# A change to a kernel

A Trainium2 kernel in raw Bass. Each change is traced through the code before it is run; then its result is given, and at the end why.

## The inputs

From the reference program:

~~~python
kernel_name = 'mk_early_fusion_d1_tok_img256_r4_c775e1'
~~~

The reference program's inputs, by name, type and shape:

~~~text
x: float32 [16, 1, 96, 96]
txt: float32 [16, 128, 64]
L0_tok_conv_w: float32 [4, 1, 2, 2]
L0_tok_conv_b: float32 [4]
L0_tok_wq: float32 [64, 64]
L0_tok_bq: float32 [64]
L0_tok_wk: float32 [64, 64]
L0_tok_bk: float32 [64]
L0_tok_wv: float32 [64, 64]
L0_tok_bv: float32 [64]
L0_tok_wo: float32 [64, 64]
L0_tok_bo: float32 [64]
L0_attn_base_phases: float32 [2048, 64]
L0_attn_Wk1: float32 [64, 64]
L0_attn_bk1: float32 [64]
L0_attn_Wk2: float32 [64, 32]
L0_attn_bk2: float32 [32]
L0_attn_Wq1: float32 [64, 64]
L0_attn_bq1: float32 [64]
L0_attn_Wq2: float32 [64, 32]
L0_attn_bq2: float32 [32]
L0_attn_Wvc: float32 [64, 64]
L0_attn_bvc: float32 [64]
L0_attn_Wvp: float32 [64, 64]
L0_attn_bvp: float32 [64]
L0_attn_Wg1: float32 [64, 16]
L0_attn_bg1: float32 [16]
L0_attn_Wg2: float32 [16, 2]
L0_attn_bg2: float32 [2]
L0_attn_ln_g: float32 [64]
L0_attn_ln_b: float32 [64]
L0_attn_Wo: float32 [64, 64]
L0_attn_bo: float32 [64]
L0_ffn_Wg: float32 [64, 8]
L0_ffn_bg: float32 [8]
L0_ffn_W1: float32 [8, 64, 256]
L0_ffn_b1: float32 [8, 256]
L0_ffn_W2: float32 [8, 256, 64]
L0_ffn_b2: float32 [8, 64]
~~~

## The kernel

This version passes the check below. Parts that the changes do not touch are left out, as marked.

~~~python
from contextlib import ExitStack
import numpy as np
import concourse.bass as bass
from concourse import mybir
F32 = mybir.dt.float32
F32R = mybir.dt.float32r
ACT = mybir.ActivationFunctionType
ALU = mybir.AluOpType
AX = mybir.AxisListType
B, IMG, D, TXT = 16, 96, 64, 128
CH = 4
PATCH = (IMG // 2) ** 2 // D
SI = CH * PATCH
SC = SI // 2
L = SI + TXT
NP = B // 2
COLS = NP * L
NWIN = COLS // 128
GW = [3, 4, 4, 4, 2]
NG = len(GW)
# ... lines 21 to 26 stand in the diff
MEND = MOFF[2] + L - 256
TAIL = L - 256
EPS = 1e-5
WARM_UP = 6
CONV = [(0, 2), (2, 4), (4, 8)]
CONV_SET = [0, 0, 1, 1, 2, 2, 2, 2]
LAST_PAIR = [(GC[g] + 128 * GW[g] - 1) // L for g in range(NG)]
# ... lines 34 to 37 left out
ROUND = 1.5 * 2.0 ** 23
PI32 = 3.1415925
COL = {}
# ... lines 41 to 43 left out
    COL[_name] = (sum(n for _, n in COL.values()), _n)
# ... lines 45 to 53 left out
BANKS = {
    "qkv": [(0, 1)] * NP, "scores": [(2 + 2 * (b % 2),) for b in range(NP)], "mix": [(7,)] * NP,
    "tok_out": [(6,)] * NP, "hidden": [(2,)] * NP, "values": [(0,)] * NP, "content": [(1,)] * NP,
    "phases": [(4,)] * NP, "memory": [(2 + 2 * (b % 2),) for b in range(NP)], "recall": [(1,)] * NP,
# ... lines 58 to 64 stand in the diff
PAIR_AT = {
    "qkv": (0, 0), "scores": (1, 1), "exps": (1, 4.7), "probs_n": (2, 0.5), "probs_t": (2, 4.5),
    "mix": (3, 3), "tok_out": (4, 4), "hidden": (9, 8), "phases": (10, 7.5), "phase_abs": (11, 0.4),
# ... lines 68 to 75 left out
FIRST_AT = {
# ... lines 77 to 80 left out
LATER_AT = {
# ... lines 82 to 85 left out
EXPERT_AT = {
# ... lines 87 to 91 left out
EXPERTS = 28
LN1_SHIFT = [0, 0, 0, 0, 0]
SHIFT = [0, 1, 1, 1, 1]
def make_plan():
    plan = []
# ... lines 97 to 100 left out
    plan += [(0.5 + t // 2, 0.01, "taps", t) for t in range(6)]
    for b in range(NP):
        plan += [(slot + b, order, stage, b) for stage, (slot, order) in PAIR_AT.items()]
# ... lines 104 to 116 stand in the diff
                 w2_d, b2_d, sel_d, out):
    with ExitStack() as ctx:
        def sb(name, shape, dt=F32):
            return ctx.enter_context(nc.sbuf_tensor(name, shape, dt))
        def sem(name):
            return ctx.enter_context(nc.semaphore(name))
# ... lines 123 to 126 left out
        ident = sb("ident", [128, 128])
# ... lines 128 to 133 left out
        w1 = sb("w1", [128, E * HID])
        w2 = sb("w2", [128, 16, 64])
        b2 = sb("b2", [16, 128])
        minus_half = sb("minus_half", [128, 8])
        phase = sb("phase", [128, 2, L])
        turns = sb("turns", [128, L])
        turn_p = sb("turn_p", [128, 2, L])
        turn_n = sb("turn_n", [128, 2, L])
        arena = sb("arena", [128, 4, 1024])
        flat = arena[:, :, :].rearrange("p a b -> p (a b)")
# ... lines 144 to 165 stand in the diff
        xn = sb("xn", [128, 2, 512])
        xn2 = sb("xn2", [128, 2, 512])
        xt = sb("xt", [128, COLS])
# ... lines 169 to 176 left out
        wo_c = sb("wo_c", [128, 128])
        bo_b = sb("bo_b", [128, 64])
        shift = sb("shift", [128, 2])
        hid = sb("hid", [128, 2, 2, L])
        trig = sb("trig", [128, 2, COLS])
        vc = sb("vc", [128, NP, 384])
        cons = trig[:, 0, :]
        ones = sb("ones", [128, 2 * L])
# ... lines 185 to 194 left out
        lg = sb("lg", [128, 8, 8])
        eq = sb("eq", [128, 8, 8])
        k1 = sb("k1", [128, 2, 8, 8])
        k2 = sb("k2", [128, 2, 8, 8])
        top = sb("top", [128, 4, 8])
# ... lines 200 to 210 stand in the diff
                                          "txt", "ident", "mask", "w1", "w2", "b2", "diag")}
        S = {n: sem(n) for n in (
# ... lines 213 to 215 left out
            "zeros", "hid_mm", "hid_sb", "vp_mm", "vp_used", "vc_mm", "vc_sb", "ph_mm", "ph_sb",
            "ph_abs", "trig_sb", "cum_sb", "pos_sb", "reduced", "base_abs", "base_trig", "base_n", "consts",
# ... lines 218 to 230 stand in the diff
            return pix[:, v, tap, PATCH * (lo - 4 * v):PATCH * (hi - 4 * v)].rearrange("p (b s) -> p b s", s=PATCH)
        def col(name, i=0, lo=0, hi=128):
            c = COL[name][0] + i
            return cols[lo:hi, c:c + 1]
# ... lines 235 to 242 left out
        def blocks(ap, width=64):
            return ap.rearrange("p (k d) -> p k d", d=width)
        def spread(ap, n, width=64):
            return ap.unsqueeze(2).to_broadcast([128, n, width])
        def over(ap, n):
            return ap.unsqueeze(1).to_broadcast([128, n, ap.shape[-1]])
        def nb(g):
            return 2 * GW[g]
        def cut(g):
            return slice(GC[g], GC[g] + 128 * GW[g])
        def added(g, e):
            return (E - 1) * g + e
        def xt_steps(g):
            return [range(w, min(w + 2, GW[g])) for w in range(0, GW[g], 2)]
        XT_DONE = [sum(len(xt_steps(k)) for k in range(g + 1)) for g in range(NG)]
# ... lines 258 to 260 left out
        def _(sp):
# ... lines 262 to 268 left out
            for h in range(2):
# ... lines 270 to 273 left out
                sp.dma_start(gate_w[r, h, :], spl_cols("gate")[r, :]).then_inc(ld["diag"], 16)
            sp.dma_start(attw[:, :], attw_d).then_inc(ld["attw"], 16)
            sp.dma_start(mask[:, 0:MOFF[2]], const_d[:, 128:128 + MOFF[2]]).then_inc(ld["mask"], 16)
            sp.dma_start(mask[128 - TAIL:128, MOFF[2]:MEND], const_d[0:TAIL, 128 + MOFF[2]:128 + MEND])\
                .then_inc(ld["mask"], 16)
            sp.dma_start(mask[0:128 - TAIL, MOFF[2]:MEND], const_d[TAIL:128, 128 + MOFF[2]:128 + MEND])\
                .then_inc(ld["mask"], 16)
# ... lines 281 to 303 stand in the diff
                        sp.dma_start(dst.rearrange("(w p) d -> p w d", p=128), src).then_inc(S["stored"], 16)
            sp.wait_ge(S["stored"], 16 * 2 * NG)
        @block.gpsimd
        def _(pool):
            steps = [0]
            def link(ins):
                steps[0] += 1
                ins.then_inc(S["pchain"], 1)
                pool.wait_ge(S["pchain"], steps[0])
            link(pool.memset(ones[:, :], 1.0))
            pool.memset(ones[:, L:L + 1], 0.0).then_inc(S["consts"], 1)
            link(pool.memset(minus_half[:, :], -0.5))
            link(pool.memset(vc_w[:, :, :], 0.0))
# ... lines 317 to 327 stand in the diff
                                   minus_half[:, 0:nb(g)], ALU.pow).then_inc(rstd_ok[kind], 1)
            for stage, i in PLAN["pool"]:
# ... lines 330 to 344 left out
                elif stage == "streams":
                    pool.wait_ge(S["cum_sb"], i + 1)
                    link(pool.tensor_tensor(cum[:, i % 2, :, :], cum[:, i % 2, :, :], turn_n[:, :, :], ALU.mult))
                    pool.tensor_tensor(h0s[:, i, :], cum[:, i % 2, 0, :], cum[:, i % 2, 1, :],
                                       ALU.add).then_inc(S["pos_sb"], 1)
                elif stage == "ln2_stats":
# ... lines 351 to 363 stand in the diff
            act.dma_start(ident[:, :], const_d[:, 0:128]).then_inc(ld["ident"], 16)
            act.dma_start(rows[:, :], rows_d).then_inc(ld["rows"], 16)
            act.dma_start(phase[:, :, :], phase_d).then_inc(ld["phase"], 16)
# ... lines 367 to 369 left out
            def first_tap(s):
                lo, hi = CONV[s]
# ... lines 372 to 376 left out
            for stage, i in PLAN["act"]:
# ... lines 378 to 475 left out
                elif stage == "route_t":
                    act.wait_ge(S["route_d"], i + 1)
                    act.activation(tl[:, i, 0:nb(i)], dl[:, i, 0:nb(i)], ACT.Tanh, scale=0.5)\
                        .then_inc(S["route_t"], 1)
                elif stage == "bias_t":
# ... lines 481 to 507 stand in the diff
            steps = [0]
            def link(ins):
                steps[0] += 1
                ins.then_inc(S["vchain"], 1)
                dve.wait_ge(S["vchain"], steps[0])
            dve.wait_ge(ld["cols"], 16)
            dve.wait_ge(ld["pix0"], 16)
            def conv_tap(s, tap):
                lo, hi = CONV[s]
# ... lines 517 to 557 left out
            def pick(n, values, one_hot, best):
                link(dve.tensor_reduce(best, values, AX.X, ALU.max))
                link(dve.tensor_tensor(eq[:, 0:n, :], values, spread(best, n, 8), ALU.is_equal))
                link(dve.tensor_tensor(eq[:, 0:n, :], eq[:, 0:n, :], over(row("rank"), n), ALU.mult))
                link(dve.tensor_reduce(top[:, 3, 0:n], eq[:, 0:n, :], AX.X, ALU.max))
                link(dve.tensor_tensor(one_hot, eq[:, 0:n, :], spread(top[:, 3, 0:n], n, 8), ALU.is_equal))
            for stage, i in PLAN["dve"]:
# ... lines 565 to 678 left out
                elif stage == "attn_out":
# ... lines 680 to 683 left out
                    dve.tensor_tensor(blocks(ns[:, i % 2, 0:n]), blocks(ps[:, bank("attn_out", i), 0:n]), spread(rstd[:, 1, i, 0:nb(i)], nb(i)),
                                      ALU.mult).then_inc(S["h1_ps"], 1)
                    dve.wait_ge(S["h1_ps"], i + 1)
                    dve.tensor_tensor(res[:, cut(i)], ns[:, i % 2, 0:n], res[:, cut(i)], ALU.add).then_inc(S["h1_sb"], 1)
                elif stage == "ln3_stats":
# ... lines 689 to 745 stand in the diff
            reader = {}
            def take(bank, read_out, count):
                if bank in reader:
                    pe.wait_ge(*reader[bank])
                reader[bank] = (S[read_out], count)
# ... lines 751 to 754 left out
            for stage, i in PLAN["pe"]:
# ... lines 756 to 817 left out
                        take(bank(stage, i, s), "xt2_sb" if second else "xt_sb", XT_DONE[i] - len(xt_steps(i)) + s + 1)
# ... lines 819 to 918 left out
                elif stage == "route":
                    pe.wait_ge(S["xt2_sb"], XT_DONE[i])
                    take(bank("route", i), "lg_sb", i + 1)
                    for w in range(GW[i]):
                        c = GC[i] + 128 * w
                        ins = pe.matmul(ps[:, bank("route", i), 16 * w:16 * w + 16], xt[:, c:c + 128], diag(gate_w),
# ... lines 925 to 932 stand in the diff
                    pe.wait_ge(S["centre"], 1)
                    pe.wait_ge(S["fold_in"], 1)
                    take(bank("fold", i), "bo_b", 1)
                    pe.matmul(ps[:, bank("fold", i), 0:128], centre[:, :], wo_g[:, :], start=True, stop=True)
                    pe.matmul(ps[:, bank("fold", i), 128:192], ln_b[:, :], attw[0:64, 128:192], start=True, stop=True)\
                        .then_inc(S["fold_mm"], 1)
                elif stage == "bias_t":
                    pe.wait_ge(ld["b2"], 16)
                    pe.wait_ge(ld["ident"], 16)
# ... lines 942 to 980 stand in the diff
def _diagonal(a):
    out = np.zeros((128, 128), np.float32)
# ... lines 983 to 985 left out
def kernel(**inputs):
# ... lines 987 to 996 left out
    col = {
# ... lines 998 to 1050 left out
~~~

## The check

Each version is built for the chip and then run in the instruction-level simulator with its race detector on. The run must end, and the outputs must be finite and agree with the reference within bounds. A version can fail by a data race, a semaphore race, a deadlock, NaN or inf, wrong values, a read of memory that it has not written, or a refusal by the build. The simulator fills memory that was never written with NaN and refuses most reads of bytes that still belong to an earlier tile. The race detector takes semaphore waits and drains, with what follows from them, as order. Queue order serves between TensorE's matmuls and transposes, except in the row-tile case below; on another engine it does not order a compute instruction's write after an earlier compute instruction's read, whatever the distance. It also counts as data races, when nothing orders them, two engines on one PSUM bank and 32-partition quadrant, reads included; two matmuls from different row tiles of one tiling mode into one bank and quadrant; and two Pool instructions in which different Q7 cores both read or both write the same 16 partitions, the cores being counted from each operand's start partition. A wait on an engine's compute instruction covers its earlier compute instructions. Most reads of SBUF or PSUM bytes last written under another tensor's name are refused, padding included.

## Change 1, to the kernel above

~~~diff
--- before.py
+++ after.py
@@ -21,6 +21,18 @@
 GC = [128 * sum(GW[:g]) for g in range(NG)]
 assert sum(GW) == NWIN
 E, HID = 8, 256
+SG = [1, 2]
+DG = [0, 3, 4]
+NS, ND = len(SG), len(DG)
+assert sorted(SG + DG) == list(range(NG)) and all(GW[g] == 4 for g in SG)
+TILE = 512
+CAP = 256 * 4 * NS
+NU = ((2 * CAP + E * (TILE - 1)) // TILE + 1) // 2
+SLOTS = E * CAP + (2 * NU - 2 * CAP // TILE) * TILE
+WROW = HID + 132
+STEPS = [("dense", e) for e in range(E)] + [("unit", u) for u in range(NU)]
+STEPS += [("dense", d) for d in range(E, E * ND)]
+STEP_OF = {name: n for n, name in enumerate(STEPS)}
 MCH = [(m, min(128, L - m)) for m in range(0, L, 128)]
 CHUNK = [(0, 0), (128, 128), (L - 128, 256)]
 MOFF = [0, L, 2 * L - 128]
@@ -58,7 +70,8 @@
     "h0_t": [(6,)] * NG, "xn_t": [(7, 6)] * NG, "mix_gate": [(6,)] * NG, "combine": [(6, 7)] * NG,
     "norm_s": [(6,)] * NG, "attn_out": [(7,)] * NG, "xn2_t": [(7, 6)] * NG, "route": [(6,)] * NG,
     "weights_t": [(6,)] * NG, "finish": [(7,)] * NG, "bias_t": [(6,)], "fold": [(7,)],
-    "expert": [(0, 2)] * (NG * E), "expert_out": [(4 + i % 2,) for i in range(NG * E)],
+    "expert": [(0, 2)] * len(STEPS), "expert_out": [(4 + i % 2,) for i in range(len(STEPS))],
+    "rank": [(6,)] * NS, "unit_t": [(7,)] * NU, "unit_b": [(6,)] * NU,
 }
 def bank(stage, i, k=0):
     return BANKS[stage][i][k]
@@ -104,13 +117,22 @@
     plan += [(slot, order, "trig", b) for b, (slot, order) in enumerate(TRIG_AT)]
     for g in range(NG):
         plan += [(slot + LAST_PAIR[g] + LN1_SHIFT[g], order, stage, g) for stage, (slot, order) in LN1_AT.items()]
-        start = EXPERTS + E * g
-        steps = FIRST_AT if g == 0 else LATER_AT
-        plan += [(slot + start + SHIFT[g], order, stage, g) for stage, (slot, order) in steps.items()]
-        for e in range(E):
-            plan += [(slot + start + e, order, stage, E * g + e) for stage, (slot, order) in EXPERT_AT.items()]
-        plan += [(start + SHIFT[g] - 2, 10.2, "wide", g), (start + E + 1, 10.7, "finish", g),
-                 (start + E + 1, 10.8, "store", g)]
+        plan += [(28 + LAST_PAIR[g] + slot / 8, order, stage, g) for stage, (slot, order) in FIRST_AT.items()
+                 if stage != "weights_t"]
+        if g in SG:
+            plan += [(28.2 + LAST_PAIR[g], 1, "rank", SG.index(g)), (28.2 + LAST_PAIR[g], 2, "scatter", SG.index(g))]
+        else:
+            plan += [(30 + LAST_PAIR[g], 11, "weights_t", g), (30 + LAST_PAIR[g], 12, "wide", g)]
+    for n, (kind, d) in enumerate(STEPS):
+        t = 45 + n
+        plan += [(t, 4, "expert", n), (t + 1, 5, "expert_out", n)]
+        if kind == "unit":
+            plan += [(t - 2, 1, "load", d), (t - 1, 1, "unit_t", d), (t + 2, 3, "unit_b", d), (t + 2, 4, "ystore", d)]
+        elif d % E == E - 1:
+            plan += [(t + 1, 6, "finish", DG[d // E]), (t + 1, 7, "store", DG[d // E])]
+    plan.append((44, 0, "tiles", 0))
+    for k in range(NS):
+        plan += [(60 + 2 * k, 1, "gather", k), (61 + 2 * k, 2, "merge", k), (61 + 2 * k, 3, "store", SG[k])]
     return [(stage, i) for _, _, stage, i in sorted(plan)]
 PLAN = {name: make_plan() for name in ("sp", "pool", "act", "dve", "pe")}
 def fusion_block(nc, x_a, x_b, cols_d, tokw_d, phase_d, rows_d, attw_d, spl_d, txt_d, const_d, w1_d,
@@ -144,22 +166,30 @@
         hidden_e = arena
         pix = flat[:, 0:1152].rearrange("p (v t b s) -> p v t (b s)", v=2, t=4, b=4)
         table = sb("table", [128, 1])
+        nought = flat[:, 2048:3072]
         centre, wo_g = flat[:, 1152:1280], flat[:, 1280:1408]
         ln_b = flat[0:64, 1408:1536]
-        featf = sb("feat", [128, NP, SI])
+        early = sb("early", [128, 5632])
+        def part(lo, *shape):
+            n = int(np.prod(shape))
+            names = "abcd"[:len(shape)]
+            sizes = {names[k]: shape[k] for k in range(1, len(shape))}
+            return early[:, lo:lo + n].rearrange(f"p ({' '.join(names)}) -> p {' '.join(names)}", **sizes)
+        featf = part(0, NP, SI)
         feat = featf[:, :, :].rearrange("p b (c s) -> p b c s", c=CH)
-        qs = sb("qs", [128, 3, SI])
-        ks = sb("ks", [128, 3, SI])
+        qs, ks = part(1152, 3, SI), part(1584, 3, SI)
         y = sb("y", [128, 2, 2, L])
         cum = sb("cum", [128, 2, 2, L])
-        vs = sb("vs", [128, 4, 256])
-        probs = sb("probs", [128, 2, 4, SI])
-        probs_t = sb("probs_t", [128, 2, 2, 2 * SI])
+        vs = part(2016, 4, 256)
+        probs, probs_t = part(3040, 2, 4, SI), part(4192, 2, 2, 2 * SI)
         mem = sb("mem", [128, 2, 2, MEND])
         negmax = sb("negmax", [128, 2, 4])
         rsum = sb("rsum", [128, 2, 4])
         rinv = sb("rinv", [128, 2, 4])
-        mixed = sb("mixed", [128, 2, SI])
+        mixed = part(5344, 2, SI)
+        xs = part(0, 3, 4, 128)
+        wu = part(1536, 3, 2, WROW)
+        xg = part(1536 + 6 * WROW, 2, TILE)
         h0s = sb("h0s", [128, NP, L])
         h0f = h0s[:, :, :].rearrange("p b l -> p (b l)")
         res = sb("res", [128, NWIN * 128])
@@ -200,11 +230,46 @@
         dl = sb("dl", [128, NG, 8])
         tl = sb("tl", [128, NG, 8])
         wsp = sb("wsp", [128, 4, 16])
+        picks = sb("picks", [128, NS, 2, 8, E])
+        chosen = sb("chosen", [128, NS, 64])
+        before = sb("before", [128, 128])
+        home = sb("home", [128, E])
+        home_2 = sb("home_2", [128, E])
+        tile_no = sb("tile_no", [128, 2 * NU])
+        keep = sb("keep", [128, E, 9])
+        upto = sb("upto", [128, NS, E, 9])
+        rank = sb("rank", [128, 8, 8])
+        at = sb("at", [128, 2, 8, 8])
+        slot = sb("slot", [128, NS, 2, 8], mybir.dt.uint32)
+        share = sb("share", [128, NS, 2, 8])
+        row_f = sb("row_f", [128, NS, 2, 8])
+        y_row = sb("y_row", [128, NS, 2, 8], mybir.dt.uint32)
+        lead = sb("lead", [128, E])
+        gaps = sb("gaps", [128, NS, 2, 8])
+        tiles = sb("tiles", [128, E])
+        jump = sb("jump", [128, E])
+        ends = sb("ends", [128, E])
+        past = turns[:, 0:2 * NU * E].rearrange("p (t e) -> p t e", e=E)
+        moved = phase[:, 0, 0:2 * NU * E].rearrange("p (t e) -> p t e", e=E)
+        gap_of = phase[:, 1, 0:128 * NS].rearrange("p (r e) -> p r e", e=E)
+        owner = sb("owner", [128, 2 * NU])
+        moves = sb("moves", [128, 2 * NU])
+        where = sb("where", [128, NU, 4], mybir.dt.int32)
+        back = vc[:, :, :].rearrange("p b c -> p (b c)")[:, 0:1024 * NS].rearrange("p (g j c) -> p g j c", g=NS, j=2)
+        x_slots = nc.dram_tensor("x_slots", [SLOTS, 64], F32, kind="Internal").ap()
+        y_slots = nc.dram_tensor("y_slots", [2 * NU * TILE, 64], F32, kind="Internal").ap()
+        w_of = nc.dram_tensor("w_of", [E, 128, WROW], F32, kind="Internal").ap()
         wt = sb("wt", [64, 2, 128])
         scaled = sb("scaled", [128, 2, 512])
         acc = sb("acc", [128, 2, 512])
-        b2_col = sb("b2_col", [128, E])
-        wide = sb("wide", [128, 2, E, 512])
+        b2_col = sb("b2_col", [128, E, 2])
+        wide_1 = sb("wide_1", [128, E, 128 * GW[DG[1]]])
+        wide_m = sb("wide_m", [128, E * 128 * max(GW[DG[0]], GW[DG[2]])])
+        wide_0 = wide_m[:, 0:E * 128 * GW[DG[0]]].rearrange("p (e c) -> p e c", e=E)
+        wide_2 = wide_m[:, 0:E * 128 * GW[DG[2]]].rearrange("p (e c) -> p e c", e=E)
+        wide = [wide_0, wide_1, wide_2]
+        yt = wide_m[:, 0:2 * TILE].rearrange("p (n c) -> p n c", n=2)
+        ys = wide_m[:, 2 * TILE:4 * TILE].rearrange("p (n c) -> p n c", n=2)
         rows_of = [nc.dram_tensor(f"rows_of{g}", [16, 128 * GW[g]], F32, kind="Internal").ap() for g in range(NG)]
         ps = ctx.enter_context(nc.psum_tensor("ps", [128, 8, 512], F32))
         ld = {n: sem("ld_" + n) for n in ("pix0", "pix1", "pix2", "cols", "tokw", "phase", "rows", "attw", "spl",
@@ -218,13 +283,17 @@
             "mem_mm", "mem_sb", "rec_mm", "rec_sb", "comb_mm", "comb_sb", "ns_mm", "ns_sb",
             "ao_mm", "h1_ps", "h1_sb", "lg_mm", "route_d", "route_t", "route_w", "wt_mm", "wt_sb", "b2_mm", "b2_sb",
             "e1_mm", "gelu", "e2_mm", "scaled_sb", "acc_sb", "stored",
-            "tap0", "rows_out", "centre", "fold_in", "fold_mm", "wo_c", "bo_b", "shift",
+            "tap0", "rows_out", "chosen", "rk_mm", "ranks", "slots", "scat", "where", "w_of", "y_rows", "nought",
+            "clear", "ut_mm", "xg_sb", "yt_sb", "ub_mm", "ys_sb", "merged", "centre", "fold_in", "fold_mm", "wo_c", "bo_b", "shift",
             "fin_mm", "out_sb", "vchain", "pchain", "lg_sb")}
         wide_ld = [sem(f"wide_ld{q}") for q in range(E // 2)]
         var_ok = [sem(f"var{k}") for k in range(3)]
         centred = [sem(f"centred{k}") for k in range(3)]
         rstd_ok = [sem(f"rstd{k}") for k in range(3)]
         xn_ok = [sem(f"xn{k}") for k in range(3)]
+        y_st = [sem(f"y_st{k}") for k in range(2)]
+        gath = [sem(f"gath{k}") for k in range(NS)]
+        unit_ld = [sem(f"unit_ld{k}") for k in range(3)]
         def pixels(s, tap):
             lo, hi = CONV[s]
             v = lo // 4
@@ -281,23 +350,63 @@
             sp.dma_start(w1[:, :], w1_d).then_inc(ld["w1"], 16)
             sp.dma_start(w2[:, :, :], w2_d).then_inc(ld["w2"], 16)
             sp.dma_start(b2[:, :], b2_d[0:16, :]).then_inc(ld["b2"], 16)
+            table_of = w_of.rearrange("e p c -> p e c")
+            b1 = COL["b1"][0]
+            sp.dma_start(table_of[:, :, 0:HID], w1_d.rearrange("p (e c) -> p e c", e=E)).then_inc(S["w_of"], 16)
+            sp.dma_start(table_of[:, :, HID:HID + 128], w2_d.rearrange("p (e c) d -> p e (c d)", e=E))\
+                .then_inc(S["w_of"], 16)
+            sp.dma_start(table_of[:, :, HID + 128:HID + 130], cols_d[:, b1:b1 + 2 * E].rearrange("p (e c) -> p e c", e=E))\
+                .then_inc(S["w_of"], 16)
+            sp.wait_ge(S["nought"], 1)
+            sp.dma_start(x_slots.rearrange("(p r) d -> p (r d)", p=128).rearrange("p (n c) -> p n c", c=1024),
+                         nought.unsqueeze(1).to_broadcast([128, SLOTS // 2048, 1024])).then_inc(S["clear"], 16)
             for stage, i in PLAN["sp"]:
-                if stage == "wide":
-                    n = 128 * GW[i]
-                    sp.wait_ge(S["wt_sb"], i + 1)
+                if stage == "bias_t":
+                    sp.wait_ge(S["b2_sb"], 1)
+                    sp.dma_start(table_of[:, :, HID + 130:HID + 132], b2_col[:, :, :]).then_inc(S["w_of"], 16)
+                elif stage == "load":
+                    if i == 0:
+                        sp.wait_ge(S["w_of"], 16 * 4)
+                        sp.wait_ge(S["tok_mm"], NP)
+                        sp.wait_ge(S["where"], 1)
+                        sp.wait_ge(S["scat"], 16 * 16 * NS)
+                    if i >= 3:
+                        sp.wait_ge(S["yt_sb"], i - 2)
+                    for h in range(2):
+                        first = sp.value_load(where[0:1, i, h:h + 1], min_val=0, max_val=SLOTS - TILE)
+                        e = sp.value_load(where[0:1, i, 2 + h:3 + h], min_val=0, max_val=E - 1)
+                        sp.dma_start(xs[:, i % 3, :, 64 * h:64 * h + 64], x_slots[bass.ds(first, TILE), :]
+                                     .rearrange("(c p) d -> p c d", p=128)).then_inc(unit_ld[i % 3], 16)
+                        sp.dma_start(wu[:, i % 3, h, :], w_of[bass.ds(e, 1), :, :].rearrange("a p d -> p (a d)"))\
+                            .then_inc(unit_ld[i % 3], 16)
+                elif stage == "ystore":
+                    sp.wait_ge(S["ys_sb"], i + 1)
+                    for h in range(2):
+                        first = TILE * (2 * i + h)
+                        sp.dma_start(y_slots[first:first + TILE, :].rearrange("(c p) d -> p c d", p=128),
+                                     ys[:, i % 2, :].rearrange("p (c h d) -> p c h d", h=2, d=64)[:, :, h, :])\
+                            .then_inc(y_st[i % 2], 16)
+                elif stage == "wide":
+                    n, k = 128 * GW[i], DG.index(i)
+                    sp.wait_ge(S["wt_sb"], k + 1)
                     for w in range(GW[i]):
-                        sp.dma_start(rows_of[i][:, 128 * w:128 * w + 128], wt[16 * w:16 * w + 16, i % 2, :])\
+                        sp.dma_start(rows_of[i][:, 128 * w:128 * w + 128], wt[16 * w:16 * w + 16, k % 2, :])\
                             .then_inc(S["rows_out"], 16)
-                    if i >= 2:
-                        sp.wait_ge(S["scaled_sb"], E * (i - 1))
-                    sp.wait_ge(S["rows_out"], 16 * sum(GW[:i + 1]))
+                    if k == 2:
+                        sp.wait_ge(S["scaled_sb"], E)
+                        for n_ in range(2):
+                            sp.wait_ge(y_st[n_], 32 * ((NU + 1 - n_) // 2))
+                    sp.wait_ge(S["rows_out"], 16 * sum(GW[g] for g in DG[:k + 1]))
                     for q in range(E // 2):
                         for h in range(2):
                             src = rows_of[i][8 * h + 2 * q:8 * h + 2 * q + 2, :].unsqueeze(0).to_broadcast([64, 2, n])
-                            sp.dma_start(wide[64 * h:64 * h + 64, i % 2, 2 * q:2 * q + 2, 0:n], src)\
+                            sp.dma_start(wide[k][64 * h:64 * h + 64, 2 * q:2 * q + 2, :], src)\
                                 .then_inc(wide_ld[q], 16)
                 elif stage == "store":
-                    sp.wait_ge(S["out_sb"], i + 1)
+                    if i in SG:
+                        sp.wait_ge(S["merged"], SG.index(i) + 1)
+                    else:
+                        sp.wait_ge(S["out_sb"], DG.index(i) + 1)
                     for h in range(2):
                         dst = out[COLS * h + GC[i]:COLS * h + GC[i] + 128 * GW[i], :]
                         src = res[:, cut(i)].rearrange("p (w h d) -> p w h d", h=2, d=64)[:, :, h, :]
@@ -317,11 +426,22 @@
             link(pool.memset(g1_w[:, :, :], 0.0))
             link(pool.memset(wsp[:, :, :], 0.0))
             pool.memset(gate_w[:, :, :], 0.0).then_inc(S["zeros"], 1)
+            pool.memset(nought, 0.0).then_inc(S["nought"], 1)
             link(pool.memset(centre[:, :], 0.0))
             pool.memset(centre[0:64, 0:64], -1.0 / 64)
             link(pool.memset(centre[64:128, 64:128], -1.0 / 64))
             pool.wait_ge(ld["ident"], 16)
             pool.tensor_tensor(centre[:, :], centre[:, :], ident[:, :], ALU.add).then_inc(S["centre"], 1)
+            link(pool.iota(home[:, :], [[CAP, E]], base=0, channel_multiplier=0,
+                           allow_small_or_imprecise_dtypes=True))
+            link(pool.iota(home_2[:, :], [[2 * CAP, E]], base=1 - TILE, channel_multiplier=0,
+                           allow_small_or_imprecise_dtypes=True))
+            link(pool.iota(tile_no[:, :], [[1, 2 * NU]], base=0, channel_multiplier=0,
+                           allow_small_or_imprecise_dtypes=True))
+            link(pool.memset(keep[:, :, :], 1.0))
+            link(pool.memset(keep[:, :, 0:1], 0.0))
+            link(pool.affine_select(before[:, :], ones[:, 0:128], [[1, 128]], ALU.is_gt, 0.0, base=0,
+                                    channel_multiplier=-1))
             def root(kind, g):
                 pool.wait_ge(var_ok[kind], g + 1)
                 pool.tensor_tensor(rstd[:, kind, g, 0:nb(g)], vare[:, kind, g, 0:nb(g)],
@@ -351,13 +471,34 @@
                     root(1, i)
                 elif stage == "ln3_stats":
                     root(2, i)
-                elif stage == "expert_out" and i % E > 0:
-                    g, e = divmod(i, E)
-                    pool.wait_ge(S["scaled_sb"], i + 1)
+                elif stage == "expert_out" and STEPS[i][0] == "dense" and STEPS[i][1] % E > 0:
+                    d = STEPS[i][1]
+                    k, e = divmod(d, E)
+                    n = 128 * GW[DG[k]]
+                    pool.wait_ge(S["scaled_sb"], d + 1)
                     if e >= 2:
-                        pool.wait_ge(S["acc_sb"], added(g, e - 1))
-                    pool.tensor_tensor(acc[:, g % 2, 0:128 * GW[g]], acc[:, g % 2, 0:128 * GW[g]],
-                                       scaled[:, i % 2, 0:128 * GW[g]], ALU.add).then_inc(S["acc_sb"], 1)
+                        pool.wait_ge(S["acc_sb"], added(k, e - 1))
+                    pool.tensor_tensor(acc[:, k % 2, 0:n], acc[:, k % 2, 0:n], scaled[:, d % 2, 0:n], ALU.add)\
+                        .then_inc(S["acc_sb"], 1)
+                elif stage == "scatter":
+                    if i == 0:
+                        pool.wait_ge(S["clear"], 16)
+                    pool.wait_ge(S["slots"], i + 1)
+                    pool.wait_ge(xn_ok[2], SG[i] + 1)
+                    for k in range(8):
+                        for j in range(2):
+                            pool.indirect_dma_start(x_slots, bass.IndirectOffsetOnAxis(ap=slot[:, i, j, k:k + 1], axis=0),
+                                                    xn2[:, SG[i] % 2, 64 * k:64 * k + 64], None).then_inc(S["scat"], 16)
+                elif stage == "gather":
+                    pool.wait_ge(S["y_rows"], 1)
+                    for k in range(2):
+                        pool.wait_ge(y_st[k], 32 * ((NU + 1 - k) // 2))
+                    pool.wait_ge(S["rec_mm"], NP)
+                    for k in range(8):
+                        for j in range(2):
+                            pool.indirect_dma_start(back[:, i, j, 64 * k:64 * k + 64], None, y_slots,
+                                                    bass.IndirectOffsetOnAxis(ap=y_row[:, i, j, k:k + 1], axis=0))\
+                                .then_inc(gath[i], 16)
         @block.scalar
         def _(act):
             act.dma_start(cols[:, :], cols_d).then_inc(ld["cols"], 16)
@@ -481,27 +622,45 @@
                     act.wait_ge(S["b2_mm"], 1)
                     for h in range(2):
                         r = slice(64 * h, 64 * h + 64)
-                        ins = act.activation(b2_col[r, :], ps[r, bank("bias_t", i), E * h:E * h + E], ACT.Copy)
+                        ins = act.activation(b2_col[r, :, :], ps[r, bank("bias_t", i), E * h:E * h + E].unsqueeze(2)
+                                             .to_broadcast([64, E, 2]), ACT.Copy)
                     ins.then_inc(S["b2_sb"], 1)
                 elif stage == "weights_t":
-                    act.wait_ge(S["wt_mm"], i + 1)
+                    k = DG.index(i)
+                    act.wait_ge(S["wt_mm"], k + 1)
+                    if k >= 2:
+                        act.wait_ge(S["rows_out"], 16 * sum(GW[g] for g in DG[:k - 1]))
+                    act.activation(wt[:, k % 2, :], ps[0:64, bank("weights_t", i), 0:128], ACT.Copy)\
+                        .then_inc(S["wt_sb"], 1)
+                elif stage == "unit_t":
+                    act.wait_ge(S["ut_mm"], i + 1)
                     if i >= 2:
-                        act.wait_ge(S["rows_out"], 16 * sum(GW[:i - 1]))
-                    act.activation(wt[:, i % 2, :], ps[0:64, bank("weights_t", i), 0:128], ACT.Copy)\
-                        .then_inc(S["wt_sb"], 1)
+                        act.wait_ge(S["e1_mm"], 2 * STEP_OF["unit", i - 2] + 2)
+                    act.activation(xg[:, i % 2, :], ps[:, bank("unit_t", i), 0:TILE], ACT.Copy).then_inc(S["xg_sb"], 1)
+                elif stage == "expert" and STEPS[i][0] == "unit":
+                    u = STEPS[i][1]
+                    for j in range(2):
+                        k = 2 * i + j
+                        act.wait_ge(S["e1_mm"], k + 1)
+                        act.wait_ge(S["e2_mm"], i - 1)
+                        for h in range(2):
+                            ins = act.activation(hidden_e[:, k % 4, TILE * h:TILE * h + TILE], ps[:, bank("expert", i, j) + h, 0:TILE],
+                                                 ACT.Gelu, bias=wu[:, u % 3, h, HID + 128 + j:HID + 129 + j])
+                        ins.then_inc(S["gelu"], 1)
                 elif stage == "expert":
-                    g = i // E
-                    n = 128 * GW[g]
+                    d = STEPS[i][1]
+                    n = 128 * GW[DG[d // E]]
                     if i == 0:
                         act.wait_ge(S["conv"], 36)
                         act.wait_ge(S["fold_mm"], 1)
+                        act.wait_ge(S["clear"], 16)
                     for j in range(2):
                         k = 2 * i + j
                         act.wait_ge(S["e1_mm"], k + 1)
                         if i >= 2:
                             act.wait_ge(S["e2_mm"], i - 1)
                         act.activation(hidden_e[:, k % 4, 0:2 * n].rearrange("p (h t) -> p h t", h=2),
-                                       ps[:, bank("expert", i, j):bank("expert", i, j) + 2, 0:n], ACT.Gelu, bias=col("b1", 2 * (i % E) + j))\
+                                       ps[:, bank("expert", i, j):bank("expert", i, j) + 2, 0:n], ACT.Gelu, bias=col("b1", 2 * (d % E) + j))\
                             .then_inc(S["gelu"], 1)
         @block.vector
         def _(dve):
@@ -689,57 +848,139 @@
                     dve.wait_ge(S["h1_sb"], i + 1)
                     if i >= 2:
                         dve.wait_ge(S["xt2_mm"], XT_DONE[i - 2])
+                    if i - 2 in SG:
+                        dve.wait_ge(S["scat"], 256 * (SG.index(i - 2) + 1))
                     moments(2, i, res[:, cut(i)], xn2[:, i % 2, :])
                 elif stage == "ln3_norm":
                     normalise(2, i, xn2[:, i % 2, :]).then_inc(xn_ok[2], 1)
                 elif stage == "route":
                     n = nb(i)
                     dve.wait_ge(S["lg_mm"], i + 1)
-                    if i >= 2:
-                        dve.wait_ge(S["route_w"], i - 1)
+                    if i in SG:
+                        one, two = picks[:, SG.index(i), 0, :, :], picks[:, SG.index(i), 1, :, :]
+                    else:
+                        k = DG.index(i)
+                        one, two = k1[:, k % 2, 0:n, :], k2[:, k % 2, 0:n, :]
+                        if k >= 2:
+                            dve.wait_ge(S["route_w"], k - 1)
                     dve.tensor_tensor(lg[:, 0:n, :], blocks(ps[:, bank("route", i), 0:8 * n], 8), over(row("bg"), n), ALU.add)\
                         .then_inc(S["lg_sb"], 1)
                     dve.wait_ge(S["lg_sb"], i + 1)
-                    pick(n, lg[:, 0:n, :], k1[:, i % 2, 0:n, :], top[:, 0, 0:n])
-                    link(dve.scalar_tensor_tensor(out=lg[:, 0:n, :], in0=k1[:, i % 2, 0:n, :], scalar=-3.0e38,
+                    pick(n, lg[:, 0:n, :], one, top[:, 0, 0:n])
+                    link(dve.scalar_tensor_tensor(out=lg[:, 0:n, :], in0=one, scalar=-3.0e38,
                                                   in1=lg[:, 0:n, :], op0=ALU.mult, op1=ALU.add))
-                    pick(n, lg[:, 0:n, :], k2[:, i % 2, 0:n, :], top[:, 1, 0:n])
+                    pick(n, lg[:, 0:n, :], two, top[:, 1, 0:n])
                     dve.tensor_tensor(dl[:, i, 0:n], top[:, 0, 0:n], top[:, 1, 0:n], ALU.subtract)\
                         .then_inc(S["route_d"], 1)
+                    if i in SG:
+                        dve.tensor_tensor(chosen[:, SG.index(i), :].rearrange("p (k e) -> p k e", e=E), one, two,
+                                          ALU.add).then_inc(S["chosen"], 1)
+                elif stage == "rank":
+                    dve.wait_ge(S["rk_mm"], i + 1)
+                    b0 = bank("rank", i)
+                    link(dve.tensor_tensor_scan(upto[:, i, :, :].rearrange("p e k -> p (e k)"),
+                                                keep[:, :, :].rearrange("p e k -> p (e k)"), ps[:, b0, 64:136], 0.0,
+                                                ALU.mult, ALU.add))
+                    dve.tensor_tensor(rank[:, :, :], blocks(ps[:, b0, 0:64], E),
+                                      upto[:, i, :, 0:8].rearrange("p e k -> p k e"), ALU.add).then_inc(S["ranks"], 1)
+                    dve.wait_ge(S["ranks"], i + 1)
+                    link(dve.tensor_tensor(at[:, :, :, :], picks[:, i, :, :, :],
+                                           rank[:, :, :].unsqueeze(1).to_broadcast([128, 2, 8, 8]), ALU.mult))
+                    link(dve.tensor_reduce(row_f[:, i, :, :], at[:, :, :, :], AX.X, ALU.add))
+                    dve.tensor_copy(slot[:, i, :, :], row_f[:, i, :, :]).then_inc(S["slots"], 1)
+                elif stage == "tiles":
+                    dve.wait_ge(S["ranks"], NS)
+                    dve.wait_ge(S["slots"], NS)
+                    dve.wait_ge(S["base_n"], 1)
+                    last = upto[:, NS - 1, :, 8]
+                    link(dve.scalar_tensor_tensor(out=ends[:, :], in0=last, scalar=2.0, in1=home_2[:, :],
+                                                  op0=ALU.mult, op1=ALU.subtract))
+                    link(dve.tensor_scalar(ends[:, :], ends[:, :], 0.5 / TILE, ROUND, ALU.mult, ALU.add))
+                    link(dve.tensor_scalar(tiles[:, :], ends[:, :], ROUND, None, ALU.subtract))
+                    dve.tensor_scalar(jump[:, :], tiles[:, :], -float(TILE), float(CAP), ALU.mult, ALU.add)
+                    link(dve.tensor_tensor_scan(ends[:, :], ones[:, 0:E], tiles[:, :], 0.0, ALU.mult, ALU.add))
+                    link(dve.tensor_tensor(past, over(ends[:, :], 2 * NU), spread(tile_no[:, :], 2 * NU, E),
+                                           ALU.is_le))
+                    dve.tensor_reduce(owner[:, :], past, AX.X, ALU.add)
+                    link(dve.tensor_tensor(moved, past, over(jump[:, :], 2 * NU), ALU.mult))
+                    link(dve.tensor_reduce(moves[:, :], moved, AX.X, ALU.add))
+                    dve.tensor_scalar(where[:, :, 2:4], owner[:, :].rearrange("p (u h) -> p u h", h=2), float(E - 1),
+                                      None, ALU.min)
+                    dve.tensor_tensor(lead[:, :], ends[:, :], tiles[:, :], ALU.subtract)
+                    dve.scalar_tensor_tensor(out=where[:, :, 0:2],
+                                             in0=tile_no[:, :].rearrange("p (u h) -> p u h", h=2),
+                                             scalar=float(TILE), in1=moves[:, :].rearrange("p (u h) -> p u h", h=2),
+                                             op0=ALU.mult, op1=ALU.add).then_inc(S["where"], 1)
+                    dve.wait_ge(S["where"], 1)
+                    link(dve.scalar_tensor_tensor(out=lead[:, :], in0=lead[:, :], scalar=float(TILE), in1=home[:, :],
+                                                  op0=ALU.mult, op1=ALU.subtract))
+                    link(dve.tensor_tensor(gap_of, picks[:, :, :, :, :].rearrange("p g j k e -> p (g j k) e"),
+                                           over(lead[:, :], 16 * NS), ALU.mult))
+                    link(dve.tensor_reduce(gaps[:, :, :, :].rearrange("p g j k -> p (g j k)"), gap_of, AX.X, ALU.add))
+                    dve.tensor_tensor(y_row[:, :, :, :], row_f[:, :, :, :], gaps[:, :, :, :], ALU.add)\
+                        .then_inc(S["y_rows"], 1)
+                elif stage == "merge":
+                    dve.wait_ge(gath[i], 16 * 16)
+                    both = back[:, i, :, :].rearrange("p j (k d) -> p (j k) d", d=64)
+                    link(dve.tensor_tensor(both, both, spread(share[:, i, :, :].rearrange("p j k -> p (j k)"), 16), ALU.mult))
+                    link(dve.tensor_tensor(back[:, i, 0, :], back[:, i, 0, :], back[:, i, 1, :], ALU.add))
+                    dve.tensor_tensor(res[:, cut(SG[i])], res[:, cut(SG[i])], back[:, i, 0, :], ALU.add)\
+                        .then_inc(S["merged"], 1)
+                elif stage == "route_t" and i in SG:
+                    dve.wait_ge(S["route_t"], i + 1)
+                    dve.tensor_scalar(share[:, SG.index(i), 0, :], tl[:, i, :], 0.5, 0.5, ALU.mult, ALU.add)
+                    link(dve.tensor_scalar(share[:, SG.index(i), 1, :], tl[:, i, :], -0.5, 0.5, ALU.mult, ALU.add))
                 elif stage == "route_t":
-                    n = nb(i)
+                    n, k = nb(i), DG.index(i)
+                    one, two = k1[:, k % 2, 0:n, :], k2[:, k % 2, 0:n, :]
                     dve.wait_ge(S["route_t"], i + 1)
                     dve.tensor_scalar(top[:, 0, 0:n], tl[:, i, 0:n], 0.5, 0.5, ALU.mult, ALU.add)
                     link(dve.tensor_scalar(top[:, 1, 0:n], tl[:, i, 0:n], -0.5, 0.5, ALU.mult, ALU.add))
-                    dve.tensor_tensor(k1[:, i % 2, 0:n, :], k1[:, i % 2, 0:n, :], spread(top[:, 0, 0:n], n, 8), ALU.mult)
-                    link(dve.tensor_tensor(k2[:, i % 2, 0:n, :], k2[:, i % 2, 0:n, :], spread(top[:, 1, 0:n], n, 8), ALU.mult))
-                    if i >= 1:
-                        dve.wait_ge(S["wt_mm"], i)
+                    dve.tensor_tensor(one, one, spread(top[:, 0, 0:n], n, 8), ALU.mult)
+                    link(dve.tensor_tensor(two, two, spread(top[:, 1, 0:n], n, 8), ALU.mult))
+                    if k >= 1:
+                        dve.wait_ge(S["wt_mm"], k)
                     dve.tensor_tensor(wsp[:, 0:GW[i], :].rearrange("p w (h e) -> p w h e", h=2),
-                                      k1[:, i % 2, 0:n, :].rearrange("p (w h) e -> p w h e", h=2),
-                                      k2[:, i % 2, 0:n, :].rearrange("p (w h) e -> p w h e", h=2), ALU.add)\
-                        .then_inc(S["route_w"], 1)
+                                      one.rearrange("p (w h) e -> p w h e", h=2),
+                                      two.rearrange("p (w h) e -> p w h e", h=2), ALU.add).then_inc(S["route_w"], 1)
+                elif stage == "unit_b":
+                    dve.wait_ge(S["ub_mm"], i + 1)
+                    if i >= 2:
+                        dve.wait_ge(y_st[i % 2], 32 * (i // 2))
+                    dve.tensor_copy(ys[:, i % 2, :], ps[:, bank("unit_b", i), 0:TILE]).then_inc(S["ys_sb"], 1)
+                elif stage == "expert_out" and STEPS[i][0] == "unit":
+                    u = STEPS[i][1]
+                    dve.wait_ge(S["e2_mm"], i + 1)
+                    if u == 0:
+                        dve.wait_ge(S["scaled_sb"], E)
+                    if u >= 2:
+                        dve.wait_ge(S["ub_mm"], u - 1)
+                    for h in range(2):
+                        r = slice(64 * h, 64 * h + 64)
+                        ins = dve.tensor_scalar(yt[r, u % 2, :], ps[r, bank("expert_out", i), 0:TILE],
+                                                wu[r, u % 3, h, HID + 130:HID + 131], None, ALU.add)
+                    ins.then_inc(S["yt_sb"], 1)
                 elif stage == "expert_out":
-                    g, e = divmod(i, E)
-                    n = 64 * nb(g)
+                    d = STEPS[i][1]
+                    k, e = divmod(d, E)
+                    n = 128 * GW[DG[k]]
                     dve.wait_ge(S["e2_mm"], i + 1)
-                    dve.wait_ge(wide_ld[e // 2], 32 * (g + 1))
+                    dve.wait_ge(wide_ld[e // 2], 32 * (k + 1))
                     if i == 0:
                         dve.wait_ge(S["b2_sb"], 1)
                     if e == 0:
-                        if g >= 2:
-                            dve.wait_ge(S["fin_mm"], g - 1)
-                        total = acc[:, g % 2, 0:n]
+                        if k >= 2:
+                            dve.wait_ge(S["fin_mm"], k - 1)
+                        total = acc[:, k % 2, 0:n]
                     else:
-                        if i >= 3:
-                            dve.wait_ge(S["acc_sb"], added(g, max(e - 2, 0)))
-                        total = scaled[:, i % 2, 0:n]
-                    dve.scalar_tensor_tensor(out=total, in0=ps[:, bank("expert_out", i), 0:n], scalar=b2_col[:, e:e + 1],
-                                             in1=wide[:, g % 2, e, 0:n], op0=ALU.add, op1=ALU.mult)\
-                        .then_inc(S["scaled_sb"], 1)
+                        if d >= 3:
+                            dve.wait_ge(S["acc_sb"], added(k, max(e - 2, 0)))
+                        total = scaled[:, d % 2, 0:n]
+                    dve.scalar_tensor_tensor(out=total, in0=ps[:, bank("expert_out", i), 0:n], scalar=b2_col[:, e, 0:1],
+                                             in1=wide[k][:, e, :], op0=ALU.add, op1=ALU.mult).then_inc(S["scaled_sb"], 1)
                 elif stage == "finish":
                     n = 64 * nb(i)
-                    dve.wait_ge(S["fin_mm"], i + 1)
+                    dve.wait_ge(S["fin_mm"], DG.index(i) + 1)
                     dve.tensor_tensor(res[:, cut(i)], ps[:, bank("finish", i), 0:n], res[:, cut(i)], ALU.add).then_inc(S["out_sb"], 1)
         @block.tensor
         def _(pe):
@@ -925,8 +1166,8 @@
                                         start=True, stop=True)
                     ins.then_inc(S["lg_mm"], 1)
                 elif stage == "weights_t":
-                    pe.wait_ge(S["route_w"], i + 1)
-                    take(bank("weights_t", i), "wt_sb", i + 1)
+                    pe.wait_ge(S["route_w"], DG.index(i) + 1)
+                    take(bank("weights_t", i), "wt_sb", DG.index(i) + 1)
                     pe.transpose(ps[0:64, bank("weights_t", i), 0:128], wsp[:, :, :].rearrange("p w k -> p (w k)"), ident[:, :])\
                         .then_inc(S["wt_mm"], 1)
                 elif stage == "fold":
@@ -942,39 +1183,79 @@
                     take(bank("bias_t", i), "b2_sb", 1)
                     pe.transpose(ps[:, bank("bias_t", i), 0:16], b2[:, :], ident[0:16, 0:16]).then_inc(S["b2_mm"], 1)
                 elif stage == "finish":
-                    pe.wait_ge(S["acc_sb"], added(i, E - 1))
-                    take(bank("finish", i), "out_sb", i + 1)
+                    k = DG.index(i)
+                    pe.wait_ge(S["acc_sb"], added(k, E - 1))
+                    take(bank("finish", i), "out_sb", k + 1)
                     for w in range(GW[i]):
-                        ins = pe.transpose(ps[:, bank("finish", i), 128 * w:128 * w + 128], acc[:, i % 2, 128 * w:128 * w + 128],
+                        ins = pe.transpose(ps[:, bank("finish", i), 128 * w:128 * w + 128], acc[:, k % 2, 128 * w:128 * w + 128],
                                            ident[:, :])
                     ins.then_inc(S["fin_mm"], 1)
+                elif stage == "rank":
+                    pe.wait_ge(S["chosen"], i + 1)
+                    if i >= 1:
+                        pe.wait_ge(S["ranks"], i)
+                    take(bank("rank", i), "ranks", i + 1)
+                    m, b0 = chosen[:, i, :], bank("rank", i)
+                    pe.matmul(ps[:, b0, 0:64], before[:, :], m, start=True, stop=True)
+                    area = ps[:, b0, 64:136].rearrange("p (e k) -> p k e", k=9)
+                    pe.matmul(area[:, 1:9, :], ones[:, 0:128], m.rearrange("p (k e) -> p k e", e=E), start=True, stop=True)
+                    pe.matmul(area[:, 0, :], ident[:, :], home[:, :] if i == 0 else upto[:, i - 1, :, 8],
+                              start=True, stop=True).then_inc(S["rk_mm"], 1)
+                elif stage == "unit_t":
+                    pe.wait_ge(unit_ld[i % 3], 64 * (i // 3 + 1))
+                    take(bank("unit_t", i), "xg_sb", i + 1)
+                    for c in range(4):
+                        ins = pe.transpose(ps[:, bank("unit_t", i), 128 * c:128 * c + 128], xs[:, i % 3, c, :], ident[:, :])
+                    ins.then_inc(S["ut_mm"], 1)
+                elif stage == "unit_b":
+                    pe.wait_ge(S["yt_sb"], i + 1)
+                    take(bank("unit_b", i), "ys_sb", i + 1)
+                    for c in range(4):
+                        ins = pe.transpose(ps[:, bank("unit_b", i), 128 * c:128 * c + 128], yt[:, i % 2, 128 * c:128 * c + 128],
+                                           ident[:, :])
+                    ins.then_inc(S["ub_mm"], 1)
                 elif stage == "expert":
-                    g = i // E
-                    n = 128 * GW[g]
-                    if i == 0:
-                        pe.wait_ge(ld["w1"], 16)
-                    pe.wait_ge(S["xt2_sb"], XT_DONE[g])
+                    kind, d = STEPS[i]
+                    if kind == "unit":
+                        n = TILE
+                        pe.wait_ge(S["xg_sb"], d + 1)
+                    else:
+                        g = DG[d // E]
+                        n = 128 * GW[g]
+                        if d == 0:
+                            pe.wait_ge(ld["w1"], 16)
+                        pe.wait_ge(S["xt2_sb"], XT_DONE[g])
                     for j in range(2):
                         take(bank("expert", i, j), "gelu", 2 * i + j + 1)
                         take(bank("expert", i, j) + 1, "gelu", 2 * i + j + 1)
-                        c = 128 * (2 * (i % E) + j)
+                        c = 128 * (2 * (d % E) + j)
                         for h in range(2):
                             r = slice(64 * h, 64 * h + 64)
-                            ins = pe.matmul(ps[:, bank("expert", i, j) + h, 0:n], w1[r, c:c + 128], xt[r, GC[g]:GC[g] + n],
-                                            start=True, stop=True)
+                            if kind == "unit":
+                                w, x = wu[r, d % 3, h, 128 * j:128 * j + 128], xg[r, d % 2, :]
+                            else:
+                                w, x = w1[r, c:c + 128], xt[r, GC[g]:GC[g] + n]
+                            ins = pe.matmul(ps[:, bank("expert", i, j) + h, 0:n], w, x, start=True, stop=True)
                         ins.then_inc(S["e1_mm"], 1)
                 elif stage == "expert_out":
-                    g = i // E
-                    n = 128 * GW[g]
+                    kind, d = STEPS[i]
                     pe.wait_ge(S["gelu"], 2 * i + 2)
-                    take(bank("expert_out", i), "scaled_sb", i + 1)
-                    if i == 0:
-                        pe.wait_ge(ld["w2"], 16)
+                    if kind == "unit":
+                        n = TILE
+                        take(bank("expert_out", i), "yt_sb", d + 1)
+                    else:
+                        n = 128 * GW[DG[d // E]]
+                        take(bank("expert_out", i), "scaled_sb", d + 1)
+                        if d == 0:
+                            pe.wait_ge(ld["w2"], 16)
                     for j in range(2):
                         for h in range(2):
-                            ins = pe.matmul(ps[64 * h:64 * h + 64, bank("expert_out", i), 0:n], w2[:, 2 * (i % E) + j, :],
-                                            hidden_e[:, (2 * i + j) % 4, n * h:n * h + n],
-                                            start=(j == 0), stop=(j == 1))
+                            if kind == "unit":
+                                w = wu[:, d % 3, h, HID + 64 * j:HID + 64 * j + 64]
+                            else:
+                                w = w2[:, 2 * (d % E) + j, :]
+                            ins = pe.matmul(ps[64 * h:64 * h + 64, bank("expert_out", i), 0:n], w,
+                                            hidden_e[:, (2 * i + j) % 4, n * h:n * h + n], start=(j == 0), stop=(j == 1))
                     ins.then_inc(S["e2_mm"], 1)
 def _stack(a):
     return np.concatenate([a, a], axis=0)
~~~

### Trace

1. Hunks in order.
- Constants: SG, DG, TILE, CAP, NU, SLOTS, WROW, STEPS.
- BANKS: expert tables sized by STEPS; new `rank` and `unit_b` in bank 6, `unit_t` in bank 7.
- `make_plan`: new slots for routing, units, scatter, gather, merge, wide and store.
- Buffers: `early` holds the old featf..mixed plus `xs`, `wu`, `xg`; `nought` lies in the arena; new routing tiles; `wide` is split and `wide_m` is shared with `yt`, `ys`; DRAM tensors `x_slots`, `y_slots`, `w_of`.
- Semaphores: y_st, gath, unit_ld and sixteen names in S.
- SP: table copies, clearing, load, ystore, wide, store.
- Pool: iotas, masks, accumulation, scatter, gather.
- ACT: b2_col, weights_t, unit_t, unit Gelu.
- DVE: rank, tiles, merge, unit_b, unit outputs.
- PE: rank, unit transposes, unit matmuls.

2. Numbers. PATCH = 36, SI = 144, L = 272, NP = 8, NWIN = 17. GC = 0, 384, 896, 1408, 1920. LAST_PAIR = 383//272 = 1, 895//272 = 3, 1407//272 = 5, 1919//272 = 7, 2175//272 = 7. CAP = 2048. NU = ((4096 + 4088)//512 + 1)//2 = (15 + 1)//2 = 8. SLOTS = 16384 + 8·512 = 20480. STEPS: 0-7 dense, 8-15 units, 16-31 dense.

3. Do 16 tiles suffice? The two groups make 4096 assignments, and the sum of ceil(c/512) over 8 experts is at most 15. They suffice. `x_slots` as 128 partitions gives 160·64 = 10240 elements each, which is 10 pieces of 1024, and SLOTS//2048 = 10. The shapes agree.

4. Does `early` hold its parts? Old parts: 1152, 432, 432, 1024, 1152, 1152, 288 sum to 5632. New: xs ends at 1536, wu at 1536 + 2328 = 3864, xg at 4888. Both fit. The load of unit 0 waits `S["tok_mm"], NP`, which follows the mixing of every pair; its deciding line on PE is left out, but the name places it after `mix`. Nothing printed contradicts the reuse.

5. Clearing: `nought` is flat 2048:3072. Pool writes it, SP waits `S["nought"], 1`, and the first Gelu into the arena waits `S["clear"], 16`. That orders the arena's reuse. The scatters wait `clear` too, so zeroes land before rows.

6. Rank operands. PE reads `before`, `ones`, `home` after `chosen`. `chosen` comes from DVE after the ln3 root on Pool, and that root stands later in Pool's program than the iotas, all linked. Three matmuls with start=True share bank 6 with disjoint columns 0-63 and 64-135; none accumulates, so clearing the written bits loses nothing. The scan reads PSUM as its one PSUM input. This part holds.

7. xn2 reuse: `if i - 2 in SG` makes ln3_stats of group 3 wait scat 256 and group 4 wait 512. Scatters sit at slots 31.2 and 33.2, with ln3 of groups 3 and 4 from 35. The scatters issue 16 DMAs of 16 per group, 256. Counts match.

8. Unit semaphores. Load i adds four DMAs of 16 to `unit_ld[i % 3]`; PE waits 64·(i//3 + 1). Load 3 waits yt_sb 1, behind which unit 0's wu reads have ended. ystore adds 32 per unit to y_st[i%2]; final values are 4·32 = 128 each, and 32·((8+1−k)//2) gives 128 for k = 0 and k = 1. The values are reachable if all eight ystores issue.

9. Can SP reach its ystores? PLAN is the same sorted list for each engine. `wide` for dense group g is at `(30 + LAST_PAIR[g], 12, "wide", g)`: g = 0 at slot 31, g = 3 at 37, g = 4 at 37. For g = 4, k = DG.index(4) = 2, and the branch `if k == 2:` executes `sp.wait_ge(S["scaled_sb"], E)` and `sp.wait_ge(y_st[n_], 32 * ((NU + 1 - n_) // 2))`, that is 128 on both.

10. Who increments y_st? Only the SP stage `ystore`: `.then_inc(y_st[i % 2], 16)`. Its plan entry is (t+2, 4) with t = 45 + n, n = 8..15, giving slots 55 to 62. The loads, also on SP, are at t−2 = 51 to 58. SP is one instruction stream, and a wait in it holds everything behind it. At slot 37 SP has issued no ystore, so y_st stays 0 and the wait for 128 never passes.

11. Could the first of the two waits release anything? scaled_sb ≥ 8 can be met: dense steps 0-7 at slots 45-52 use `wide[0]`, issued by SP at slot 31, and w1, w2 loaded earlier. So the other engines run through group 0. SP then stands at y_st[0] for ever. PE stops at unit_t 0 on `unit_ld[0]`, since its load never issues; the rest follow. No other path raises y_st. This is a cycle of SP on itself, on every schedule.

12. Another cycle stands behind it. Merge 0 is at (61, 2) on DVE and waits gath[0] 256; Pool's gather waits both y_st at 128; ystore 7 needs ys_sb 8, made by DVE's unit_b 7 at (62, 3), after merge 0. Likewise expert_out of n = 15 is at (61, 5) and SP's store of group 1 at (61, 3) precedes ystore 6 at (61, 4). So the merge slots would block by themselves too.

13. Is anything met sooner? SBUF growth: wide falls from 8192 to 7168 floats per partition and the new small tiles add about 1230, so growth is near 1 KiB; the total cannot be formed from the printed lines. `value_load` reads `where` after its semaphore, and `slot` is uint32 from a copy. wt and wsp reuse for k = 2 waits rows_out 48 and wt_mm 2, both reached before slot 37's wide. No unordered pair appears in what runs before the stall.

14. Weighing: the wait in `wide` of group 4, at slot 37, for stores that the same queue issues at slots 55 to 62 is certain. The merge cycle at 61 is certain as well, but comes later. Neither depends on data or timing. The forecast is that the run does not end.

Verdict before the run: it deadlocks (chance of passing: 3 in 100).

### Result

The version failed with a semaphore race.

~~~text
SemaphoreRace: DVE (I-2388) waits for semaphore $194 scat >= 256, which can be met by Pool (I-737) (incremented it to 16), Pool (I-740) (incremented it to 32), Pool (I-743) (incremented it to 48), Pool (I-746) (incremented it to 64), Pool (I-749) (incremented it to 80), Pool (I-752) (incremented it to 96), Pool (I-755) (incremented it to 112), Pool (I-758) (incremented it to 128), Pool (I-761) (incremented it to 144), Pool (I-764) (incremented it to 160), Pool (I-767) (incremented it to 176), Pool (I-770) (incremented it to 192), Pool (I-773) (incremented it to 208), Pool (I-776) (incremented it to 224), Pool (I-779) (incremented it to 240), Pool (I-782) (incremented it to 256) and also by Pool (I-791) (incremented it to 272), Pool (I-794) (incremented it to 288), Pool (I-797) (incremented it to 304), Pool (I-800) (incremented it to 320), Pool (I-803) (incremented it to 336), Pool (I-806
~~~

## Trying a fix

The message says that `scat >= 256` has two sets of suppliers. Its first sixteen increments are scatter 0; those to 272 and beyond are scatter 1, where the text is cut. The wait is `ln3_stats` of group 3. Pool issues scatter 1 without waiting for scatter 0, so its completions can fill the count while `xn2` is still read. A repair can order them after the first 256; a Pool wait does so without new semaphores. The groups of `wide` likewise share `wide_ld`; as a precaution SP waits for `32 * k` first. Steps 9, 10 and 12 also hold: group 4's `wide` and the merge and its store precede the ystores they need. Their plan slots must move past 62.

~~~diff
--- before.py
+++ after.py
@@ -123,5 +123,6 @@
             plan += [(28.2 + LAST_PAIR[g], 1, "rank", SG.index(g)), (28.2 + LAST_PAIR[g], 2, "scatter", SG.index(g))]
         else:
-            plan += [(30 + LAST_PAIR[g], 11, "weights_t", g), (30 + LAST_PAIR[g], 12, "wide", g)]
+            plan += [(30 + LAST_PAIR[g], 11, "weights_t", g),
+                     (63 if g == DG[2] else 30 + LAST_PAIR[g], 12, "wide", g)]
     for n, (kind, d) in enumerate(STEPS):
         t = 45 + n
@@ -133,5 +134,5 @@
     plan.append((44, 0, "tiles", 0))
     for k in range(NS):
-        plan += [(60 + 2 * k, 1, "gather", k), (61 + 2 * k, 2, "merge", k), (61 + 2 * k, 3, "store", SG[k])]
+        plan += [(64 + 2 * k, 1, "gather", k), (65 + 2 * k, 2, "merge", k), (65 + 2 * k, 3, "store", SG[k])]
     return [(stage, i) for _, _, stage, i in sorted(plan)]
 PLAN = {name: make_plan() for name in ("sp", "pool", "act", "dve", "pe")}
@@ -399,4 +400,6 @@
                     sp.wait_ge(S["rows_out"], 16 * sum(GW[g] for g in DG[:k + 1]))
                     for q in range(E // 2):
+                        if k >= 1:
+                            sp.wait_ge(wide_ld[q], 32 * k)
                         for h in range(2):
                             src = rows_of[i][8 * h + 2 * q:8 * h + 2 * q + 2, :].unsqueeze(0).to_broadcast([64, 2, n])
@@ -484,4 +487,6 @@
                     if i == 0:
                         pool.wait_ge(S["clear"], 16)
+                    else:
+                        pool.wait_ge(S["scat"], 256 * i)
                     pool.wait_ge(S["slots"], i + 1)
                     pool.wait_ge(xn_ok[2], SG[i] + 1)
~~~

Scatter 1 now starts after the 256 counted increments, and each later `wide` after 32 or 64 on its semaphore, so neither wait has a second supplier. The last ystore is at slot 62, `wide` of group 4 at 63, gathers at 64 and 66, and group 4's first `expert_out` at 70, so these waits look backward in the plan. No buffer or semaphore is added. The main risk is an ordering fault in reused `vc`, `turns`, `phase` or `early`, whose other users are left out. Chance of passing: 60 in 100.

The patched version failed with a data race.

~~~text
RaceCondition: Single-core race (core 0)
WRITE(top) without proper synchronization with prior op READ(top) which is DVE instruction #481, but this WRITE is only synchronized with DVE instructions through #480.
Prior Instruction I-2494 : DVE TensorTensor wait:S[vchain]>=153 out=[dt.float32@dl_set+32:[[40, 128], [1, 4]]] in=[dt.float32@top_set:[[32, 128], [1, 4]], dt.float32@top_set+8:[[32, 128], [1, 4]]] op=AluOpType.subtract  update:S[route_d]++1
Current Instruction I-2496 : DVE TensorScalarPtr wait:S[route_t]>=4 out=[dt.float32@top_set:[[32, 128], [1, 8]]] in=[dt.float32@tl_set+24:[[40, 128], [1, 8]], 0.5, 0.5] op0=AluOpType.mult reverse0=False op1=AluOpType.add reverse1=False apply_transpose=False is_tensor_scalar_addr=False is_scalar_tensor_tensor=False is_tensor_tensor_scan=False negate_second_output=False 
~~~

### A second try, on top of the first

The run no longer shows the `scat` race; a fault behind it appears, and it stopped before showing whether the slot moves suffice. Groups 3 and 4 share LAST_PAIR 7 and now the same `FIRST_AT` slots, so the sorted plan gives DVE `route` 3, `route` 4, `route_t` 3. The subtract into `dl_set+32`, group 4, reads `top`. Next, `route_t` 3 waits only for `route_t` 4, a count that follows the subtract of group 3, and overwrites `top`. DVE queue order does not order that write after the read. The slot line in `make_plan` set it off. The reader must finish before `top` is written again, so a wait for `route_d` directly after the subtract serves every later writer. `route_t` needs none: its readers of `top` stand before a link.

~~~diff
--- before.py
+++ after.py
@@ -878,4 +878,5 @@
                     dve.tensor_tensor(dl[:, i, 0:n], top[:, 0, 0:n], top[:, 1, 0:n], ALU.subtract)\
                         .then_inc(S["route_d"], 1)
+                    dve.wait_ge(S["route_d"], i + 1)
                     if i in SG:
                         dve.tensor_tensor(chosen[:, SG.index(i), :].rearrange("p (k e) -> p k e", e=E), one, two,
~~~

The subtract is the fifth increment of `route_d`, and DVE now passes it before `route_t` 3 writes `top`. DVE alone raises `route_d`, once per group in order, so each wait is met by the instruction before it and cannot deadlock. The printed reuse of `wsp`, `k1`, `wide_m`, `xs`, `wu` and `ys` has its waits. What remains is hidden: `tiles` reuses `turns` and `phase`, the gather reuses `vc`, and their earlier readers are left out. Chance of passing: 66 in 100.

The patched version passed the check.

The run confirms that the patched version ends with correct values (not run on a chip). The patch cures both reported races and the plan cycles. The Pool wait gives up any overlap of the two scatters; one semaphore per group would have kept it. The `wide_ld` waits were added as a precaution, and no run proves their need.

## Why change 1 failed

Where only DMAs raise a semaphore, a wait below its final total can prove the earlier ones complete only if later increments are ordered after it or after those it counts. The Trainium skill's DMA page gives the reason: a DMA's engines finish independently. Before the change no printed line had a DMA read `xn2`; the `xt2_mm` wait guarded its reuse.

The second rule is the check's: DVE queue order does not order a write after an earlier read. Before, the routing of groups 3 and 4 was placed from `EXPERTS + E * g`, with the same `LATER_AT` and `SHIFT`, so each stage stood eight slots apart. After the change both groups have the same slots.

A chip could be harmed by the first fault: stale-count release may let DVE overwrite rows still being scattered, giving wrong inputs (not run on a chip). Whether the order on `top` could fail on a chip is not shown by these runs; the `route_d` wait meets the check's rule.

The trace in hindsight. Step 7 went wrong. It quoted `if i - 2 in SG`, put the scatters at 31.2 and 33.2 before ln3 of group 3, and closed with "Counts match". The number was right; who could supply it was never asked. The trace's own placement puts both batches ahead of the first wait. Its "from 35" is unsupported: the formula gives 35 plus `slot / 8` with a slot from `FIRST_AT`, which is not printed.

Step 13's "No unordered pair" is therefore false, and the second run shows another such pair, on `top`. The trace never compared the routing entries of groups 3 and 4, which now interleave. Step 14 forecast a fault that no run reported.

Steps 9 and 10 stand on the code: SP at 37 waits for `y_st` stores that it issues from 55 on. Step 11 is right that SP never passes, but wrong about where it stops. PE's `unit_t` 0 stands at (52, 1), ahead of `expert_out` 6 at (52, 5), and needs a load that SP has not issued. So `scaled_sb` ends at 6, and SP already stands at `sp.wait_ge(S["scaled_sb"], E)`. The cycle that stops it therefore runs through PE and DVE, and is not one of SP on itself. Step 12's merge cycle stands too. The patched version has neither: `wide` of `DG[2]` moves to 63, after the last ystore at 62, the gathers to 64 and 66, and the merges to 65 and 67.

To carry over. When several batches of DMAs add to one semaphore, check for each wait below the final total whether every later batch is ordered after that wait or after the increments it counts; if one is ordered after neither, a matching count does not prove that the earlier batch has finished. When a plan is re-slotted, check also which stages of two groups now interleave on one scratch buffer.
